# A change to a kernel

A Trainium2 kernel in raw Bass. Each change is traced through the code before it is run; then its result is given, and at the end why.

## The inputs

From the reference program:

~~~python
kernel_name = 'mk_perceiver_d2_seqx_r4_6f8087'
~~~

The reference program's inputs, by name, type and shape:

~~~text
x: float32 [64, 32, 256]
ctx_1024: float32 [64, 257, 256]
L0_xattn_Wq: float32 [256, 256]
L0_xattn_bq: float32 [256]
L0_xattn_Wk: float32 [256, 256]
L0_xattn_bk: float32 [256]
L0_xattn_Wv: float32 [256, 256]
L0_xattn_bv: float32 [256]
L0_xattn_Wo: float32 [256, 256]
L0_xattn_bo: float32 [256]
L0_attn_Wq: float32 [256, 256]
L0_attn_bq: float32 [256]
L0_attn_Wk: float32 [256, 256]
L0_attn_bk: float32 [256]
L0_attn_Wv: float32 [256, 256]
L0_attn_bv: float32 [256]
L0_attn_Wp: float32 [256, 256]
L0_attn_bp: float32 [256]
L0_ffn_router_w: float32 [32, 256]
L0_ffn_router_b: float32 [32]
L0_ffn_weights1: float32 [32, 256, 64]
L0_ffn_bias1: float32 [32, 64]
L0_ffn_weights2: float32 [32, 64, 256]
L0_ffn_bias2: float32 [32, 256]
L1_xattn_Wq: float32 [1024, 256]
L1_xattn_bq: float32 [1024]
L1_xattn_Wk: float32 [1024, 256]
L1_xattn_bk: float32 [1024]
L1_xattn_Wv: float32 [1024, 256]
L1_xattn_bv: float32 [1024]
L1_xattn_Wo: float32 [256, 1024]
L1_xattn_bo: float32 [256]
L1_attn_Wq: float32 [256, 256]
L1_attn_bq: float32 [256]
L1_attn_Wk: float32 [256, 256]
L1_attn_bk: float32 [256]
L1_attn_Wv: float32 [256, 256]
L1_attn_bv: float32 [256]
L1_attn_Wo: float32 [256, 256]
L1_attn_bo: float32 [256]
L1_ffn_gate_w: float32 [8, 256]
L1_ffn_gate_up_w: float32 [8, 2048, 256]
L1_ffn_down_w: float32 [8, 256, 1024]
~~~

## The kernel

This version passes the check below. Parts that the changes do not touch are left out, as marked.

~~~python
from contextlib import ExitStack
import numpy as np
import concourse.bass as bass
from concourse import mybir
F32 = mybir.dt.float32
U32 = mybir.dt.uint32
BF16 = mybir.dt.bfloat16
F32R = mybir.dt.float32r
ACT = mybir.ActivationFunctionType
ALU = mybir.AluOpType
AX = mybir.AxisListType
P = 128
D = 256
KT = D // P
B, L = 64, 32
TOK = B * L
TILES = TOK // P
BPT = P // L
CH = 512
PASSES = TOK // CH
TPC = CH // P
NH = 16
HD = D // NH
NEG = -1.0e30
EPS = 1e-5
PARTS = ((0, 0), (0, 1), (1, 0))
class Scope:
    def __init__(self, nc, ctx, tag):
        self.nc, self.ctx, self.tag, self.sems = nc, ctx, tag, []
        ctx.callback(self.free_semaphores)
    def sb(self, name, shape, dt=F32):
        return self.ctx.enter_context(self.nc.sbuf_tensor(f"{self.tag}_{name}", shape, dt))
    def ps(self, name, shape, dt=F32):
        return self.ctx.enter_context(self.nc.psum_tensor(f"{self.tag}_{name}", shape, dt))
    def sem(self, name):
        self.sems.append(self.nc.alloc_semaphore(name=f"{self.tag}_{name}"))
        return self.sems[-1]
    def free_semaphores(self):
        if self.sems:
            self.nc.clear_and_free_semaphores(self.sems)
            self.nc.all_engine_barrier()
class Carve:
    def __init__(self, region):
        self.region, self.at = region, 0
    def sb(self, name, shape, dt=F32):
        n = int(np.prod(shape[1:])) // (2 if dt is BF16 else 1)
        assert self.at + n <= self.region.shape[1], name
        v = self.region[0:shape[0], self.at:self.at + n]
        self.at += n
        if dt is not F32:
            v = v.bitcast(dt)
        if len(shape) == 2:
            return v
# ... lines 54 to 59 stand in the diff
    if not isinstance(value, int) or value > 0:
        eng.wait_ge(sem, value)
def take_wait(nc, g):
    nc.vector.memset(g["spare"][:, :], 0.0)
def pipelined(eng, steps):
    steps(0, None, 1)
    steps(1, 0, 2)
    with eng.Fori(2, PASSES - 1) as c:
        steps(c, c - 1, c + 1)
    steps(PASSES - 1, PASSES - 2, None)
    steps(None, PASSES - 1, None)
def first_then_loop(eng, n, body):
    body(0)
    with eng.Fori(1, n) as c:
        body(c)
def half(t, i, by):
    if isinstance(t, int):
        return (t // 2 + 1) * by
    return (t - i) * (by // 2) + by
def rope_tables():
    half = HD // 2
    inv = (1.0 / np.float32(10000.0) ** (np.arange(0, HD, 2, dtype=np.float32) / np.float32(HD))).astype(np.float32)
    freqs = np.arange(L, dtype=np.float32)[:, None] * inv[None, :]
    emb = np.concatenate((freqs, freqs), axis=-1)
    sign = np.where(np.arange(HD) < half, -1.0, 1.0).astype(np.float32)
    cos = np.cos(emb).astype(np.float32)
    sin = np.sin(emb).astype(np.float32) * sign[None, :]
    return np.tile(cos.T, (P // HD, 1)).copy(), np.tile(sin.T, (P // HD, 1)).copy()
def layer_norm_moments(nc, dve, X, c, s, buf, n=TPC, at=None):
    at = c if at is None else at
    for t in range(n):
        nc.vector.bn_stats(buf["st"][:, t, :], X[:, bass.ds(at * n + t, 1), :]).then_inc(s["st"], 1)
    dve.wait_ge(s["st"], c * n + n)
    take_wait(nc, s["g"])
    for t in range(n):
        nc.vector.bn_aggr(buf["mv"][:, t, :], buf["st"][:, t, :]).then_inc(s["mv"], 1)
def layer_norm_shift(nc, dve, c, s, buf, n=TPC):
    dve.wait_ge(s["rs"], c + 1)
    nc.vector.scalar_tensor_tensor(out=buf["nb"][:, 0:n], in0=buf["mv"][:, 0:n, 0], scalar=-1.0,
                                   in1=buf["rs"][:, 0:n], op0=ALU.mult, op1=ALU.mult).then_inc(s["nb"], 1)
def layer_norm_dve(nc, dve, X, c, s, buf, n=TPC):
    layer_norm_moments(nc, dve, X, c, s, buf, n)
    layer_norm_shift(nc, dve, c, s, buf, n)
def layer_norm_pool(nc, pool, c, s, buf, n=TPC):
    pool.wait_ge(s["mv"], c * n + n)
    nc.gpsimd.tensor_tensor(buf["ve"][:, 0:n], buf["mv"][:, 0:n, 1], s["g"]["eps"][:, 0:n], ALU.add).then_inc(s["ve"], 1)
    pool.wait_ge(s["ve"], c + 1)
    nc.gpsimd.tensor_tensor(buf["rs"][:, 0:n], buf["ve"][:, 0:n], buf["mhalf"][:, 0:n], ALU.pow).then_inc(s["rs"], 1)
def layer_norm_shift_pool(nc, pool, c, s, buf):
    pool.wait_ge(s["rs"], c + 1)
    nc.gpsimd.tensor_tensor(buf["mr"][:, :], buf["mv"][:, :, 0], buf["rs"][:, :], ALU.mult).then_inc(s["mr"], 1)
    pool.wait_ge(s["mr"], c + 1)
    nc.gpsimd.tensor_tensor(buf["nb"][:, :], s["g"]["zero"][:, :], buf["mr"][:, :], ALU.subtract).then_inc(s["nb"], 1)
def layer_norm_act(nc, act, X, XN, c, s, buf, xn_free, n=TPC, at=None):
    at = c if at is None else at
    act.wait_ge(s["nb"], c + 1)
    wait(act, xn_free, c)
    for t in range(n):
        nc.scalar.activation(XN[:, t, :], X[:, bass.ds(at * n + t, 1), :], ACT.Identity,
                             bias=buf["nb"][:, t:t + 1], scale=buf["rs"][:, t:t + 1]).then_inc(s["xn"], 1)
def layer_norm_buffers(a):
    return {"st": a.sb("ln_stats", [P, TPC, 6]), "mv": a.sb("ln_mean_var", [P, TPC, 2]),
            "ve": a.sb("ln_var_eps", [P, TPC]), "rs": a.sb("ln_rstd", [P, TPC]),
            "nb": a.sb("ln_shift", [P, TPC]), "mhalf": None}
def layer_norm_semaphores(a, g):
    return {"g": g, **{k: a.sem("ln_" + k) for k in ("st", "mv", "ve", "rs", "nb", "xn")}}
class Layer:
    def __init__(self, tag, first, causal, rope, ctx):
        self.tag, self.first, self.causal, self.rope, self.ctx = tag, first, causal, rope, ctx
# ... lines 129 to 139 left out
def small_attentions(nc, tag, X, g, dram, over_heads, layers, x_rest=None, slots=None, tables_of_next=None, cross_weights=None):
# ... lines 141 to 144 left out
    with ExitStack() as ctx:
        a = Scope(nc, ctx, tag)
        sb, ps, sem = a.sb, a.ps, a.sem
        for ly in layers:
            ly.w, ly.loads, ly.s_w = {}, [], sem(f"{ly.tag}_weights_loaded")
            for kind in "qkvo":
                ly.w[kind] = sb(f"{ly.tag}_w{kind}", [P, KT, D])
                ly.loads.append((ly.w[kind][:, :, :], dram[f"{ly.tag}_{kind}T"].rearrange("(k p) n -> p k n", p=P)))
# ... lines 153 to 181 left out
        S = sb("s", [P, TPC, NH, L])
# ... lines 183 to 205 left out
        pR = ps("psR", [P, 4, 512])
        pS = ps("psS", [P, 4, 512])
# ... lines 208 to 224 left out
        with nc.Block() as block:
            @block.sync
            def _(sp):
# ... lines 228 to 251 left out
            def _(pe):
                def turn(n, t):
                    pe.wait_ge(s["xn"], n.n * TPC + t + 1)
                    for k in range(KT):
                        mm = nc.tensor.transpose(pS[:, 1 + 2 * k, t * P:(t + 1) * P], XN[:, t, k * P:(k + 1) * P],
                                                 g["ident"][:, :])
# ... lines 258 to 371 left out
            def _(dve):
# ... lines 373 to 491 left out
            def _(act):
# ... lines 493 to 566 left out
            def _(pool):
# ... lines 568 to 629 left out
        self.iota, self.before = a.sb("iota", [P, NE0]), a.sb("before", [P, P])
# ... lines 631 to 640 left out
                      (self.tile_value[:, :], dram["tile_value"]), (self.pads[:, :], dram["pad_rows"])]
        self.all_loaded = 16 * len(self.loads)
    def begin(self, sp):
        for dst, src in self.loads:
            sp.dma_start(dst, src).then_inc(self.loaded, 16)
def routed_ffn0(nc, tag, X, g, dram, nxt, pre):
    with ExitStack() as ctx:
        a = Scope(nc, ctx, tag)
        sb, sem = a.sb, a.sem
        xr = nc.dram_tensor("x_rows0", (1 + TOK, D), F32, kind="Internal").ap()
        ys = nxt.y_slots
        XN = pre.xn
        RW, RB, IOTA, TRI, TN = pre.router, pre.bias, pre.iota, pre.before, pre.tile_no
        PB, YB = 6, 4
        N = TILES0 // 2
        W0 = sb("w_experts", [P, NE0, FW])
        E32 = sb("tile_expert", [1, TILES0], U32)
        ID = sb("token_of_slot", [P, TILES0], U32)
        HT = [sb(f"hidden_t{i}", [H0 + 1, 2, P]) for i in range(2)]
        ONE = sb("ones", [P, P])
        ZR = sb("zeros", [1, D])
        XTR = [sb(f"xt_routed{i}", [P, KT, CH]) for i in range(2)]
        LG = sb("logits", [P, TPC, NE0])
        M8 = sb("max8", [P, TPC, 8])
        I8 = sb("idx8", [P, TPC, 8], U32)
        IF = sb("idx", [P, TPC])
        OH = sb("onehot", [P, TILES, NE0])
        CP = sb("counted", [P, TILES + 1, NE0])
        RK = sb("rank_of", [P, TILES, NE0])
        SX = sb("rank_masked", [P, TILES, NE0])
        RO = sb("own_rank", [P, TILES])
        RH = sb("rank_high", [P, TILES])
        HI, LO = sb("rank_tile", [P, TILES]), sb("rank_row", [P, TILES])
        NT = sb("tiles_of", [P, 2, NE0])
        TB = sb("first_tile", [P, 6, NE0])
        TX = sb("first_tile_masked", [P, TILES, NE0])
        T0, TL = sb("first_tile_of", [P, TILES]), sb("tile_of", [P, TILES])
        OHP = sb("row_onehot", [P, TILES, P], BF16)
        OHT = sb("tile_onehot", [P, TILES, TILES0], BF16)
        VAL = sb("tile_onehot_values", [P, TILES, 2, TILES0], BF16)
        LF = sb("list_f", [P, 2, TILES0])
        PD = sb("pad_list", [P, TILES0])
        PF = sb("slot_f", [P, TILES])
        GE = sb("tile_past", [1, TILES0, NE0 - 1])
        EF = sb("tile_expert_f", [1, TILES0])
        ST = sb("ln_stats", [P, TILES, 6])
        MV = sb("ln_mean_var", [P, TILES, 2])
        VE, RS, NS = (sb("ln_" + k, [P, TILES]) for k in ("var_eps", "rstd", "shift"))
        EP, MH = sb("eps", [P, TILES]), sb("minus_half", [P, TILES])
        XS = [sb(f"xs{i}", [P, 2, D]) for i in range(PB)]
        W1 = [sb(f"w1_{i}", [P, 2, KT * H0 + 1]) for i in range(YB)]
        XT = [sb(f"xt{i}", [P, 2, KT, P]) for i in range(2)]
        Y = [sb(f"y{i}", [P, 2, D]) for i in range(YB)]
        GROUPS = ((0, TPC), (TPC, 2 * TPC), (2 * TPC, TILES))
        s_w0, s_one, s_zr, s_xd = sem("experts_loaded"), sem("ones_made"), sem("zeros_made"), sem("x_rows_stored")
        s_c, s_ms, s_mv, s_ve, s_rs, s_nb, s_xn = (sem(k) for k in (
            "constants", "ln_stats", "ln_moments", "ln_var_eps", "ln_rstd", "ln_shift", "xn"))
        s_xt, s_xte, s_lg = sem("x_routed_transposed"), sem("xt_routed_ready"), sem("logits")
        s_oh, s_rk, s_rd, s_st = sem("onehot"), sem("ranks"), sem("ranks_out"), sem("step")
        s_lo, s_ohp, s_oht, s_li = sem("rank_rows"), sem("row_onehots"), sem("tile_onehots"), sem("list")
        s_vp, s_vt = sem("row_values"), sem("tile_values")
        s_id, s_e, s_pos = sem("tokens_known"), sem("experts_known"), sem("slots_known")
        s_xs = [sem(f"rows_gathered{i}") for i in range(PB)]
        s_wc = sem("first_weights_copied")
        s_ys = [sem(f"y_stored{i}") for i in range(YB)]
        s_t, s_te, s_h, s_hr = sem("x_transposed"), sem("xt_ready"), sem("hidden"), sem("hidden_ready")
        s_y, s_ye = sem("y_projected"), sem("y_ready")
        bank = [a.ps(f"bank{i}", [P, 512]) for i in range(8)]
        pT = [[bank[2 * i + k] for k in range(KT)] for i in range(2)]
# ... lines 710 to 715 stand in the diff
        def own(c):
            return slice(c * TPC, (c + 1) * TPC)
        def uses(u, n):
            return u // n + 1
        with nc.Block() as block:
            @block.sync
            def _(sp):
                for q in range(0, NE0, NE0 // 4):
                    sp.dma_start(W0[:, q:q + NE0 // 4, :], dram["ffn0_w"][q:q + NE0 // 4].rearrange("e p n -> p e n")
                                 ).then_inc(s_w0, 16)
                sp.wait_ge(s_zr, 1)
                sp.dma_start(xr[0:1, :], ZR[:, :]).then_inc(s_xd, 16)
                rows = xr[1:1 + TOK, :].rearrange("(t p) d -> p t d", p=P)
                for c in range(PASSES):
                    sp.wait_ge(s_xn, c * TPC + TPC)
                    sp.dma_start(rows[:, own(c), :], XN[:, own(c), :]).then_inc(s_xd, 16)
                for u in range(N):
                    sp.wait_ge(s_ye, u + 1)
                    sp.dma_start(ys[2 * u * P:(2 * u + 2) * P, :].rearrange("(j p) d -> p j d", p=P), Y[u % YB][:, :, :]
                                 ).then_inc(s_ys[u % YB], 16)
                for i in range(YB):
                    sp.wait_ge(s_ys[i], 16 * len(range(i, N, YB)))
            @block.tensor
            def _(pe):
                def turn_routed(c):
                    wait(pe, s_xte, (c - 1) * KT)
                    for t in range(TPC):
                        pe.wait_ge(s_xn, c * TPC + t + 1)
                        for k in range(KT):
                            mm = nc.tensor.transpose(pT[c % 2][k][:, t * P:(t + 1) * P],
                                                     XN[:, c * TPC + t, k * P:(k + 1) * P], g["ident"][:, :])
                    mm.then_inc(s_xt, 1)
                def logits(c):
                    pe.wait_ge(s_xte, c * KT + KT)
                    wait(pe, s_oh, (c - 1) * TPC)
                    for t in range(TPC):
                        for k in range(KT):
                            mm = nc.tensor.matmul(pL[c % 2][:, t, :], XTR[c % 2][:, k, t * P:(t + 1) * P],
                                                  RW[:, k, :], start=(k == 0), stop=(k == KT - 1))
                    mm.then_inc(s_lg, 1)
                def ranks(c):
                    pe.wait_ge(s_oh, c * TPC + TPC)
                    wait(pe, s_rd, c - 1)
                    chosen = OH[:, own(c), :]
                    nc.tensor.matmul(pC[c % 2][:, 0], TRI[:, :], chosen, start=True, stop=True)
                    nc.tensor.matmul(pC[c % 2][:, 1], ONE[:, :], chosen, start=True, stop=True).then_inc(s_rk, 1)
                def token_list():
                    for t in range(TILES):
                        pe.wait_ge(s_vp, 1 if t < TILES - TPC else 2)
                        pe.wait_ge(s_vt, 1 if t < TILES - TPC else 2)
                        pe.wait_ge(s_ohp, t + 1)
                        mm = nc.tensor.matmul(pI[:, 0:2 * TILES0], OHP[:, t, :],
                                              VAL[:, t, :, :].rearrange("p n k -> p (n k)"), start=(t == 0),
                                              stop=(t == TILES - 1))
                    mm.then_inc(s_li, 1)
                def turn(u):
                    pe.wait_ge(s_xs[u % PB], 32 * uses(u, PB))
                    wait(pe, s_te, u - 1)
                    for j in range(2):
                        for k in range(KT):
                            mm = nc.tensor.transpose(pX[u % 2][:, j, k, :], XS[u % PB][:, j, k * P:(k + 1) * P],
                                                     g["ident"][:, :])
                    mm.then_inc(s_t, 1)
                def second_weights(t):
                    e = pe.value_load(E32[0:1, t:t + 1], min_val=0, max_val=NE0 - 1)
                    return W0[0:H0 + 1, :, :].rearrange("p e n -> p (e n)")[:, bass.ds(e * FW + (KT * H0 + 1), D)]
                def hidden(u):
                    pe.wait_ge(s_wc, u + 1)
                    pe.wait_ge(s_te, u + 1)
                    wait(pe, s_hr, u - 1)
                    for j in range(2):
                        for k in range(KT):
                            mm = nc.tensor.matmul(pH[u % 2][:, j, :], W1[u % YB][:, j, k * H0:(k + 1) * H0],
                                                  XT[u % 2][:, j, k, :], start=(k == 0), stop=(k == KT - 1))
                    mm.then_inc(s_h, 1)
                def out(u):
                    w2 = [second_weights(2 * u + j) for j in range(2)]
                    pe.wait_ge(s_hr, u + 1)
                    wait(pe, s_ye, u - 1)
                    for j in range(2):
                        mm = nc.tensor.matmul(pY[u % 2][:, j, :], HT[u % 2][:, j, :],
                                              w2[j],
# ... lines 798 to 803 stand in the diff
                    logits(c)
                    if c + 1 < PASSES:
                        turn_routed(c + 1)
# ... lines 807 to 813 stand in the diff
                for u in range(N + 2):
                    if u < N:
                        turn(u)
                    if 0 <= u - 1 < N:
                        hidden(u - 1)
                    if u >= 2:
                        out(u - 2)
            @block.vector
            def _(dve):
                count = [0]
                def step(ins):
                    count[0] += 1
                    ins.then_inc(s_st, 1)
                    dve.wait_ge(s_st, count[0])
                def route(c):
                    dve.wait_ge(s_lg, c + 1)
                    step(nc.vector.tensor_tensor(LG[:, :, :], pL[c % 2],
                                                 RB[:, :].unsqueeze(1).to_broadcast([P, TPC, NE0]), ALU.add))
                    for t in range(TPC):
                        ins = nc.vector.max(M8[:, t, :], LG[:, t, :])
                    step(ins)
                    for t in range(TPC):
                        ins = nc.vector.max_index(I8[:, t, :], M8[:, t, :], LG[:, t, :])
                    step(ins)
                    step(nc.vector.tensor_copy(IF[:, :], I8[:, :, 0]))
                    for t in range(TPC):
                        nc.vector.tensor_scalar(OH[:, c * TPC + t, :], IOTA[:, :], IF[:, t:t + 1], None,
                                                ALU.is_equal).then_inc(s_oh, 1)
                def counted(c):
                    dve.wait_ge(s_rk, c + 1)
                    for t in range(TPC):
                        n = c * TPC + t
                        step(nc.vector.tensor_tensor(CP[:, n + 1, :], CP[:, n, :], pC[c % 2][:, 1, t, :], ALU.add))
                    nc.vector.tensor_tensor(RK[:, own(c), :], pC[c % 2][:, 0], CP[:, own(c), :], ALU.add
                                            ).then_inc(s_rd, 1)
                def floor_of_tiles(part, whole, rows, shift):
                    step(nc.vector.tensor_scalar(part, rows, 1.0 / P, shift, ALU.mult, ALU.add))
                    step(nc.vector.tensor_scalar(whole, part, WHOLE, None, ALU.add))
                    step(nc.vector.tensor_scalar(whole, whole, -WHOLE, None, ALU.add))
                def own_rank(c):
                    dve.wait_ge(s_rd, c + 1)
                    step(nc.vector.tensor_tensor(SX[:, own(c), :], RK[:, own(c), :], OH[:, own(c), :], ALU.mult))
                    step(nc.vector.tensor_reduce(RO[:, own(c)], SX[:, own(c), :], AX.X, ALU.add))
                    floor_of_tiles(RH[:, own(c)], HI[:, own(c)], RO[:, own(c)], -ROUND)
                    nc.vector.scalar_tensor_tensor(out=LO[:, own(c)], in0=HI[:, own(c)], scalar=-float(P),
                                                   in1=RO[:, own(c)], op0=ALU.mult, op1=ALU.add).then_inc(s_lo, 1)
                def tiles_onehot(first, last):
                    n = last - first
                    step(nc.vector.tensor_tensor(TL[:, first:last], T0[:, first:last], HI[:, first:last], ALU.add))
                    nc.vector.tensor_tensor(OHT[:, first:last, :],
                                            TN[:, :].unsqueeze(1).to_broadcast([P, n, TILES0]),
                                            TL[:, first:last].unsqueeze(2).to_broadcast([P, n, TILES0]),
                                            ALU.is_equal).then_inc(s_oht, 1)
                    dve.wait_ge(s_oht, 1 if first == 0 else 2)
                    nc.vector.tensor_tensor(VAL[:, first:last, 1, :], OHT[:, first:last, :],
                                            pre.tile_value[:, first:last].unsqueeze(2).to_broadcast([P, n, TILES0]),
                                            ALU.mult).then_inc(s_vt, 1)
                def moments(n):
                    first, last = GROUPS[n]
                    for t in range(first, last):
                        nc.vector.bn_stats(ST[:, t, :], X[:, t, :]).then_inc(s_ms, 1)
                    dve.wait_ge(s_ms, last)
                    take_wait(nc, g)
                    for t in range(first, last):
                        nc.vector.bn_aggr(MV[:, t, :], ST[:, t, :]).then_inc(s_mv, 1)
                def shift(n):
                    group = slice(*GROUPS[n])
                    dve.wait_ge(s_rs, n + 1)
                    nc.vector.scalar_tensor_tensor(out=NS[:, group], in0=MV[:, group, 0], scalar=-1.0, in1=RS[:, group],
                                                   op0=ALU.mult, op1=ALU.mult).then_inc(s_nb, 1)
# ... lines 884 to 954 left out
            def _(act):
# ... lines 956 to 991 left out
            def _(pool):
# ... lines 993 to 1058 left out
def cross_attention(nc, tag, X, g, dram, w):
    with ExitStack() as ctx:
        a = Scope(nc, ctx, tag)
        sb, ps, sem = a.sb, a.ps, a.sem
# ... lines 1063 to 1102 left out
        pS = [ps(f"pS{j}", [P, 512]) for j in range(RT4)]
        pA = [ps(f"pA{j}", [P, 512]) for j in range(2)]
        pM = [ps(f"pM{j}", [P, 512]) for j in range(2)]
# ... lines 1106 to 1117 left out
        with nc.Block() as block:
            @block.sync
            def _(sp):
# ... lines 1121 to 1135 left out
            def _(pe):
# ... lines 1137 to 1141 left out
                def turn_x(c):
                    wait(pe, s_p, (c - 1) * XB * RT4 + XB * RT4)
                    for t in range(XTP):
                        pe.wait_ge(s["xn"], c * XTP + t + 1)
                        for k in range(KT):
                            mm = nc.tensor.transpose(pS[k][:, t * P:(t + 1) * P], XN[:, t, k * P:(k + 1) * P],
                                                     g["ident"][:, :])
# ... lines 1149 to 1186 left out
                def turn(c, b):
                    gb, i = c * XB + b, b % 2
                    wait(pe, s_plo, gb * KT)
                    for k in range(KT):
                        for t in range(RT4):
                            if k == 0:
                                pe.wait_ge(s_p, gb * RT4 + t + 1)
                            mm = nc.tensor.transpose(pA[k][:, t * P:(t + 1) * P], PRv[:, i, t, k * P:(k + 1) * P],
                                                     g["ident"][:, :])
# ... lines 1196 to 1269 left out
            def _(dve):
# ... lines 1271 to 1366 left out
            def _(act):
# ... lines 1368 to 1438 left out
            def _(pool):
# ... lines 1440 to 1483 left out
NE1 = 8
# ... lines 1485 to 1487 left out
SLOT_TILES = (TOP * TOK + NE1 * (P - 1)) // P
XE1 = D + 4
class SlotTables:
    def __init__(self, nc, a, XP, dram, out):
        self.xr = nc.dram_tensor("x_rows", (1 + TOK, XE1), F32, kind="Internal").ap()
        self.router = a.sb("router_w", [P, KT, NE1])
        self.before = a.sb("before", [P, P])
        self.iota = a.sb("iota", [P, NE1])
# ... lines 1496 to 1501 left out
        self.loads = [(self.router[:, :, :], dram["ffn1_rT"].rearrange("(k p) n -> p k n", p=P)),
                      (self.before[:, :], dram["before"]), (self.iota[:, :], dram["iota32"][:, 0:NE1]),
# ... lines 1504 to 1516 left out
        sp.dma_start(self.xr[0:1, :], zeros[0:1, :]).then_inc(self.zeroed, 16)
        sp.dma_start(self.out[0:P, :], zeros[:, 0:D]).then_inc(self.zeroed, 16)
def routed_ffn1(nc, tag, XP, g, dram, out, pre):
    with ExitStack() as ctx:
        a = Scope(nc, ctx, tag)
        sb, ps, sem = a.sb, a.ps, a.sem
        X = XP[:, :, 0:D]
        DW, W1, E0 = (XP[:, :, D + n] for n in range(3))
        RING = 4
        WR = [sb(f"w_gate_up{i}", [P, KT, 2 * F1]) for i in range(RING)]
        WD = sb("w_down", [P, NE1, FT1 * D])
        carve = Carve(sb("routing", [P, 10240]))
        XF = XP[:, :, :].rearrange("p t d -> p (t d)")
        XS = XF[:, 3 * F1:3 * F1 + 2 * XE1].rearrange("p (i d) -> p i d", i=2)
        LI = sb("token_of_slot", [P, SLOT_TILES], U32)
        E32 = sb("tile_expert", [1, SLOT_TILES], U32)
        EF = sb("tile_expert_f", [P, SLOT_TILES])
        PN = pre.partition_no
        xr = pre.xr
        s_wd = sem("down_weights_loaded")
        s_xs = [sem(f"rows_gathered{i}") for i in range(2)]
        def gather(pool, t):
            pool.indirect_dma_start(XS[:, t % 2, :], None, xr, bass.IndirectOffsetOnAxis(ap=LI[:, t:t + 1], axis=0)
                                    ).then_inc(s_xs[t % 2], 16)
        with ExitStack() as ctx2:
            a2 = Scope(nc, ctx2, tag + "r")
            XT = [carve.sb(f"xt{i}", [P, KT, CH]) for i in range(2)]
            ST = carve.sb("ln_stats", [P, TILES, 6])
            MV = carve.sb("ln_mean_var", [P, TILES, 2])
            VE = carve.sb("ln_var_eps", [P, TILES])
            RS = carve.sb("ln_rstd", [P, TILES])
            NB = carve.sb("ln_shift", [P, TILES])
            EPS_ = carve.sb("eps", [P, TILES])
            MHALF = carve.sb("minus_half", [P, TILES])
            LG = carve.sb("logits", [P, TILES, NE1])
            M8 = carve.sb("max8", [P, TILES, 8])
            I8 = carve.sb("idx8", [P, TILES, 8], U32)
            IX = carve.sb("idx", [P, TILES, TOP])
            OH = carve.sb("onehots", [P, TOP, TILES, NE1])
            CN = carve.sb("chosen", [P, TILES, NE1])
            CP = carve.sb("counted", [P, TILES + 1, NE1])
            NT = carve.sb("tiles_of", [P, 2, NE1])
            TB = carve.sb("first_tile", [P, 4, NE1])
            SL = carve.sb("rank_of", [P, TILES, NE1])
            SX = carve.sb("rank_masked", [P, TOP, TILES, NE1])
            RO = carve.sb("own_rank", [P, TOP, TILES])
            RH = carve.sb("rank_high", [P, TOP, TILES])
            HI, LO = carve.sb("rank_tile", [P, TOP, TILES]), carve.sb("rank_row", [P, TOP, TILES])
            TX = carve.sb("first_tile_masked", [P, TOP, TILES, NE1])
            T0, TL = carve.sb("first_tile_of", [P, TOP, TILES]), carve.sb("tile_of", [P, TOP, TILES])
            OHP = carve.sb("row_onehot", [P, TOP, TILES, P], BF16)
            OHT = carve.sb("tile_onehot", [P, TOP, TILES, SLOT_TILES], BF16)
            VAL = carve.sb("tile_onehot_values", [P, TOP, TILES, 2, SLOT_TILES], BF16)
            LF = carve.sb("list_f", [P, 2, SLOT_TILES])
            EX = carve.sb("exp2", [P, TILES])
            E1 = carve.sb("exp_sum", [P, TILES])
            DF = carve.sb("diff", [P, TILES])
            GE = carve.sb("tile_past", [P, SLOT_TILES, NE1 - 1])
            WT = carve.sb("weights", [P, TILES])
            ONE = carve.sb("ones", [P, P])
            s_c, s_st, s_mv, s_ve, s_rs, s_nb = (a2.sem("constants"), a2.sem("ln_stats"), a2.sem("ln_moments"),
                                                 a2.sem("ln_var_eps"), a2.sem("ln_rstd"), a2.sem("ln_shift"))
            s_xn, s_xt, s_xte = a2.sem("xn"), a2.sem("x_transposed"), a2.sem("xt_ready")
            s_lg, s_lgo, s_step = a2.sem("logits"), a2.sem("logits_out"), a2.sem("step")
            s_df, s_ex, s_cn, s_rk, s_rd = (a2.sem("diff"), a2.sem("exp2"), a2.sem("chosen"), a2.sem("ranks"),
                                            a2.sem("ranks_out"))
            s_wt, s_e, s_xd = a2.sem("weights_known"), a2.sem("tiles_known"), a2.sem("x_rows_stored")
            s_lo, s_ohp, s_oht = a2.sem("rank_rows"), a2.sem("row_onehots"), a2.sem("tile_onehots")
            s_ohd, s_vp, s_vt = a2.sem("second_row_onehots"), a2.sem("row_values"), a2.sem("tile_values")
# ... lines 1586 to 1593 stand in the diff
                @block.sync
                def _(sp):
                    for e in range(NE1):
                        sp.dma_start(WD[:, e, :].rearrange("p (f n) -> p f n", f=FT1),
                                     dram["ffn1_d"][e].rearrange("(f p) n -> p f n", p=P)).then_inc(s_wd, 16)
                    rows = xr[1:1 + TOK, :].rearrange("(t p) d -> p t d", p=P)
                    for c in range(PASSES):
                        sp.wait_ge(s_xn, c * TPC + TPC)
                        sp.wait_ge(s_wt, c + 1)
                        sp.dma_start(rows[:, own(c), :], XP[:, own(c), :]).then_inc(s_xd, 16)
                @block.tensor
                def _(pe):
                    def turn(c):
                        wait(pe, s_xte, (c - 1) * KT)
                        for t in range(TPC):
                            pe.wait_ge(s_xn, c * TPC + t + 1)
                            for k in range(KT):
                                mm = nc.tensor.transpose(pT[c % 2][k][:, t * P:(t + 1) * P],
                                                         X[:, c * TPC + t, k * P:(k + 1) * P], g["ident"][:, :])
                        mm.then_inc(s_xt, 1)
                    def logits(c):
                        pe.wait_ge(s_xte, c * KT + KT)
                        wait(pe, s_lgo, c - 1)
                        for t in range(TPC):
                            for k in range(KT):
                                mm = nc.tensor.matmul(pL[c % 2][:, t, :], XT[c % 2][:, k, t * P:(t + 1) * P],
                                                      pre.router[:, k, :], start=(k == 0), stop=(k == KT - 1))
                        mm.then_inc(s_lg, 1)
                    def ranks(c):
                        pe.wait_ge(s_cn, c + 1)
                        wait(pe, s_rd, c - 1)
                        nc.tensor.matmul(pC[c % 2][:, 0], pre.before[:, :], CN[:, own(c), :], start=True, stop=True)
                        nc.tensor.matmul(pC[c % 2][:, 1], ONE[:, :], CN[:, own(c), :], start=True, stop=True
                                         ).then_inc(s_rk, 1)
                    def token_list():
                        for i in range(TOP):
                            pe.wait_ge(s_vp, i + 1)
                            pe.wait_ge(s_vt, i + 1)
                            for t in range(TILES):
                                pe.wait_ge(s_ohp if i == 0 else s_ohd, t + 1)
                                mm = nc.tensor.matmul(pT[0][0][:, 0:2 * SLOT_TILES], OHP[:, i, t, :],
                                                      VAL[:, i, t].rearrange("p n k -> p (n k)"),
# ... lines 1636 to 1648 stand in the diff
                    def step(ins):
                        count[0] += 1
                        ins.then_inc(s_step, 1)
                        dve.wait_ge(s_step, count[0])
                    def moments(first, last):
                        for t in range(first, last):
                            nc.vector.bn_stats(ST[:, t, :], X[:, t, :]).then_inc(s_st, 1)
                        dve.wait_ge(s_st, last)
                        take_wait(nc, g)
                        for t in range(first, last):
                            nc.vector.bn_aggr(MV[:, t, :], ST[:, t, :]).then_inc(s_mv, 1)
                    def shift(group, first, last):
                        dve.wait_ge(s_rs, group)
                        nc.vector.scalar_tensor_tensor(out=NB[:, first:last], in0=MV[:, first:last, 0], scalar=-1.0,
                                                       in1=RS[:, first:last], op0=ALU.mult, op1=ALU.mult
                                                       ).then_inc(s_nb, 1)
                    def route(c):
                        dve.wait_ge(s_lg, c + 1)
                        nc.vector.tensor_copy(LG[:, own(c), :], pL[c % 2][:, :, :]).then_inc(s_lgo, 1)
                        dve.wait_ge(s_lgo, c + 1)
                        for t in range(c * TPC, c * TPC + TPC):
                            ins = nc.vector.max(M8[:, t, :], LG[:, t, :])
                        step(ins)
                        for t in range(c * TPC, c * TPC + TPC):
                            ins = nc.vector.max_index(I8[:, t, :], M8[:, t, :], LG[:, t, :])
                        step(ins)
                        nc.vector.tensor_tensor(DF[:, own(c)], M8[:, own(c), 1], M8[:, own(c), 0], ALU.subtract
                                                ).then_inc(s_df, 1)
                        step(nc.vector.tensor_copy(IX[:, own(c), :], I8[:, own(c), 0:TOP]))
                        for i in range(TOP):
                            ins = nc.vector.tensor_tensor(OH[:, i, own(c), :],
                                                          pre.iota[:, :].unsqueeze(1).to_broadcast([P, TPC, NE1]),
                                                          IX[:, own(c), i].unsqueeze(2).to_broadcast([P, TPC, NE1]),
                                                          ALU.is_equal)
                        step(ins)
                        nc.vector.tensor_tensor(CN[:, own(c), :], OH[:, 0, own(c)], OH[:, 1, own(c)], ALU.add
                                                ).then_inc(s_cn, 1)
                    def weights(c):
                        nc.vector.tensor_copy(E0[:, own(c)], IX[:, own(c), 0])
                        dve.wait_ge(s_ex, c + 1)
                        step(nc.vector.tensor_scalar(E1[:, own(c)], EX[:, own(c)], 1.0, None, ALU.add))
                        step(nc.vector.reciprocal(WT[:, own(c)], E1[:, own(c)]))
                        step(nc.vector.tensor_tensor(W1[:, own(c)], WT[:, own(c)], EX[:, own(c)], ALU.mult))
                        nc.vector.tensor_tensor(DW[:, own(c)], WT[:, own(c)], W1[:, own(c)], ALU.subtract
                                                ).then_inc(s_wt, 1)
                    def floor_of_tiles(part, whole, rows, shift):
                        step(nc.vector.tensor_scalar(part, rows, 1.0 / P, shift, ALU.mult, ALU.add))
                        step(nc.vector.tensor_scalar(whole, part, WHOLE, None, ALU.add))
                        step(nc.vector.tensor_scalar(whole, whole, -WHOLE, None, ALU.add))
                    def own_ranks(c):
                        dve.wait_ge(s_rk, c + 1)
                        for t in range(TPC):
                            n = c * TPC + t
                            step(nc.vector.tensor_tensor(CP[:, n + 1, :], CP[:, n, :], pC[c % 2][:, 1, t, :], ALU.add))
                        nc.vector.tensor_tensor(SL[:, own(c), :], pC[c % 2][:, 0], CP[:, own(c), :], ALU.add
                                                ).then_inc(s_rd, 1)
                        dve.wait_ge(s_rd, c + 1)
                        for i in range(TOP):
                            ins = nc.vector.tensor_tensor(SX[:, i, own(c)], SL[:, own(c), :], OH[:, i, own(c)], ALU.mult)
                        step(ins)
                        for i in range(TOP):
                            ins = nc.vector.tensor_reduce(RO[:, i, own(c)], SX[:, i, own(c)], AX.X, ALU.add)
                        step(ins)
                        floor_of_tiles(RH[:, :, own(c)], HI[:, :, own(c)], RO[:, :, own(c)], -ROUND)
                        nc.vector.scalar_tensor_tensor(out=LO[:, :, own(c)], in0=HI[:, :, own(c)], scalar=-float(P),
                                                       in1=RO[:, :, own(c)], op0=ALU.mult, op1=ALU.add).then_inc(s_lo, 1)
                        dve.wait_ge(s_lo, c + 1)
                        for t in range(c * TPC, c * TPC + TPC):
                            nc.vector.tensor_scalar(OHP[:, 1, t, :], pre.rows[:, :], LO[:, 1, t:t + 1], None,
# ... lines 1718 to 1733 left out
                    step(nc.vector.tensor_copy(TB[:, 0, 1:NE1], NT[:, 1, 0:NE1 - 1]))
                    for n in range(3):
                        d = 1 << n
                        nc.vector.tensor_copy(TB[:, n + 1, 0:d], TB[:, n, 0:d])
                        step(nc.vector.tensor_tensor(TB[:, n + 1, d:NE1], TB[:, n, d:NE1], TB[:, n, 0:NE1 - d],
                                                     ALU.add))
                    first = TB[:, 3, :]
                    for i in range(TOP):
                        ins = nc.vector.tensor_tensor(TX[:, i], first.unsqueeze(1).to_broadcast([P, TILES, NE1]),
# ... lines 1743 to 1762 left out
                    step(nc.vector.tensor_tensor(
                        GE[:, :, :], pre.tile_no[:, :].unsqueeze(2).to_broadcast([P, SLOT_TILES, NE1 - 1]),
                        first[:, 1:NE1].unsqueeze(1).to_broadcast([P, SLOT_TILES, NE1 - 1]), ALU.is_ge))
# ... lines 1766 to 1769 left out
                def _(act):
# ... lines 1771 to 1796 left out
                def _(pool):
# ... lines 1798 to 1820 left out
        with ExitStack() as ctx2:
            a2 = Scope(nc, ctx2, tag + "e")
            HT = XF[:, 0:2 * F1].rearrange("p (i f) -> p i f", i=2)
            XST = XF[:, 3 * F1 + 2 * XE1:3 * F1 + 2 * XE1 + 2 * D].rearrange("p (i k t) -> p i k t", i=2, k=KT)
            Y = a2.sb("y", [P, 2, D])
            WP = a2.sb("weight_part", [P, SLOT_TILES])
            WS = a2.sb("slot_weight", [P, SLOT_TILES])
            PR = a2.sb("pad_row", [P, SLOT_TILES])
            ID = a2.sb("rows", [P, SLOT_TILES], U32)
            s_ys = a2.sem("y_added")
            s_pr, s_id, s_wp, s_ws = a2.sem("pad_row"), a2.sem("row_known"), a2.sem("weight_part"), a2.sem("slot_weight")
            s_t, s_te = a2.sem("x_transposed"), a2.sem("xt_ready")
            s_g, s_u, s_ge, s_h = a2.sem("gate"), a2.sem("up"), a2.sem("gelu"), a2.sem("hidden")
            s_y, s_ye = a2.sem("down"), a2.sem("y_ready")
            s_wr = [a2.sem(f"gate_up_loaded{i}") for i in range(RING)]
            pX = a2.ps("pX", [P, KT, P])
            pG = [a2.ps(f"pG{j}", [P, 512]) for j in range(2)]
            pU = [a2.ps(f"pU{j}", [P, 512]) for j in range(2)]
            pY = a2.ps("pY", [P, D])
# ... lines 1840 to 1854 left out
            with nc.Block() as block:
                @block.sync
                def _(sp):
                    def step(t, r):
                        wait(sp, s_u, 2 * t - 2 * RING + 2)
                        e = sp.value_load(E32[0:1, bass.ds(t, 1)], min_val=0, max_val=NE1 - 1)
# ... lines 1861 to 1864 left out
                def _(pe):
                    def turn(t, i):
                        pe.wait_ge(s_xs[i], half(t, i, 16))
                        wait(pe, s_te, t)
                        for k in range(KT):
                            mm = nc.tensor.transpose(pX[:, k, :], XS[:, i, k * P:(k + 1) * P], g["ident"][:, :])
                        mm.then_inc(s_t, 1)
                    def gate_up(t, r):
                        pe.wait_ge(s_wr[r], loaded(t, r))
                        pe.wait_ge(s_te, t + 1)
                        for n in range(2):
                            for bank, off, done in ((pG, 0, s_g), (pU, F1, s_u)):
                                wait(pe, s_ge if bank is pG else s_h, 2 * t + n - 1)
                                for f in range(FT1 // 2):
                                    at = off + (n * (FT1 // 2) + f) * P
                                    for k in range(KT):
                                        mm = nc.tensor.matmul(bank[n][:, f * P:(f + 1) * P], WR[r][:, k, at:at + P],
                                                              XST[:, r % 2, k, :], start=(k == 0), stop=(k == KT - 1))
                                mm.then_inc(done, 1)
                    def down(t, i):
                        e = pe.value_load(E32[0:1, bass.ds(t, 1)], min_val=0, max_val=NE1 - 1)
# ... lines 1886 to 1900 left out
                    pe.wait_ge(s_wd, 16 * NE1)
# ... lines 1902 to 1904 left out
                def _(act):
# ... lines 1906 to 1914 left out
                def _(pool):
# ... lines 1916 to 1932 left out
                def _(dve):
# ... lines 1934 to 1967 left out
def load_phase(nc, dram, X, g):
    x = dram["x"].rearrange("(t p) d -> p t d", p=P)
    loads = [(X[:, 0:TPC, :], x[:, 0:TPC, :])]
    loads += [(g["ident"][:, :], dram["ident"])]
    with nc.Block() as block:
        @block.sync
        def _(sp):
# ... lines 1975 to 1978 left out
        def _(pool):
# ... lines 1980 to 1982 left out
def build_program(nc, dram, out):
    with ExitStack() as ctx:
# ... lines 1985 to 1987 left out
        shapes = {"ident": [P, P], "mhalf": [P, TPC], "zero": [P, TPC], "eps": [P, TPC], "spare": [P, 1]}
        g = {name: a.sb(name, shape) for name, shape in shapes.items()}
        g.update(loaded=a.sem("loaded"), x_rest=a.sem("x_rest_loaded"), made=a.sem("made"))
        load_phase(nc, dram, X, g)
        x = dram["x"].rearrange("(t p) d -> p t d", p=P)
        with ExitStack() as ctx2:
            a2 = Scope(nc, ctx2, "L1w")
            w = CrossWeights(a2, dram)
            tables = RouterTables(a2.sem, w.mixed[:, :, :, :].rearrange("p k h t -> p (k h t)")[:, FT * D:], dram)
# ... lines 1997 to 2004 left out
def lay_out(inputs):
# ... lines 2006 to 2008 left out
    for tag, (pre, wo, bo) in SMALL.items():
        for kind in "qkv":
            arr[f"{tag}_{kind}T"] = f[f"{pre}W{kind}"].T
# ... lines 2012 to 2044 left out
    arr.update(ident=np.eye(P, dtype=np.float32), cos=cos, sin=sin,
# ... lines 2046 to 2062 left out
~~~

## The check

Each version is built for the chip and then run in the instruction-level simulator with its race detector on. The run must end, and the outputs must be finite and agree with the reference within bounds. A version can fail by a data race, a semaphore race, a deadlock, NaN or inf, wrong values, a read of memory that it has not written, or a refusal by the build. The simulator fills memory that was never written with NaN and refuses most reads of bytes that still belong to an earlier tile.

## Change 1, to the kernel above

~~~diff
--- before.py
+++ after.py
@@ -54,6 +54,9 @@
         names = "abcd"[:len(shape) - 1]
         return v.rearrange(f"p ({' '.join(names)}) -> p {' '.join(names)}",
                            **{k: size for k, size in zip(names, shape[1:])})
+def keep_busy(nc, g, spare, n):
+    for _ in range(n):
+        nc.tensor.matmul(spare, g["ident"][:, :], g["ident"][:, :], start=True, stop=True)
 def is_first(c):
     return isinstance(c, int) and c == 0
 def wait(eng, sem, value):
@@ -710,6 +713,8 @@
         pL = [bank[4 + i][:, 0:TPC * NE0].rearrange("p (t e) -> p t e", t=TPC) for i in range(2)]
         pC = [bank[6 + i][:, 0:2 * TPC * NE0].rearrange("p (n t e) -> p n t e", n=2, t=TPC) for i in range(2)]
         pI = bank[0]
+        spare = bank[7][:, 3 * P:4 * P]
+        spare_late = bank[4][:, 3 * P:4 * P]
         pX = [bank[1 + i][:, :].rearrange("p (j k t) -> p j k t", j=2, k=KT) for i in range(2)]
         pH = [bank[3 + i][0:H0, 0:2 * P].rearrange("p (j t) -> p j t", j=2) for i in range(2)]
         pY = [bank[5 + i][:, :].rearrange("p (j d) -> p j d", j=2) for i in range(2)]
@@ -798,6 +803,7 @@
                                               start=True, stop=True)
                     mm.then_inc(s_y, 1)
                 pe.wait_ge(pre.loaded, pre.all_loaded)
+                keep_busy(nc, g, spare, 16)
                 pe.wait_ge(s_one, 1)
                 turn_routed(0)
                 for c in range(PASSES):
@@ -807,7 +813,9 @@
                     if c > 0:
                         ranks(c - 1)
                 ranks(PASSES - 1)
+                keep_busy(nc, g, spare_late, 24)
                 token_list()
+                keep_busy(nc, g, spare_late, 12)
                 pe.wait_ge(s_rd, PASSES)
                 pe.wait_ge(s_e, 1)
                 pe.wait_ge(s_w0, 64)
@@ -1586,8 +1594,11 @@
             s_li, s_id = a2.sem("list"), a2.sem("tokens_known")
             GROUPS = ((0, TPC), (TPC, 2 * TPC), (2 * TPC, TILES))
             pT = [[a2.ps(f"pT{i}{k}", [P, 512]) for k in range(KT)] for i in range(2)]
-            pL = [a2.ps(f"pL{i}", [P, TPC, NE1]) for i in range(2)]
-            pC = [a2.ps(f"pC{i}", [P, 2, TPC, NE1]) for i in range(2)]
+            logit_bank = [a2.ps(f"pL{i}", [P, 512]) for i in range(2)]
+            count_bank = [a2.ps(f"pC{i}", [P, 512]) for i in range(2)]
+            pL = [b[:, 0:TPC * NE1].rearrange("p (t e) -> p t e", t=TPC) for b in logit_bank]
+            pC = [b[:, 0:2 * TPC * NE1].rearrange("p (n t e) -> p n t e", n=2, t=TPC) for b in count_bank]
+            spare, spare_late = (b[:, 3 * P:4 * P] for b in (count_bank[1], logit_bank[0]))
             def own(c):
                 return slice(c * TPC, (c + 1) * TPC)
             with nc.Block() as block:
@@ -1636,13 +1647,16 @@
                                                       start=(i == 0 and t == 0), stop=(i == TOP - 1 and t == TILES - 1))
                         mm.then_inc(s_li, 1)
                     pe.wait_ge(pre.loaded, pre.all_loaded)
+                    keep_busy(nc, g, spare, 16)
                     turn(0)
                     for c in range(PASSES):
                         logits(c)
                         if c + 1 < PASSES:
                             turn(c + 1)
                         ranks(c)
+                    keep_busy(nc, g, spare_late, 20)
                     token_list()
+                    keep_busy(nc, g, spare_late, 12)
                 @block.vector
                 def _(dve):
                     count = [0]
~~~

### Trace

1. Hunks in order.
   - `keep_busy(nc, g, spare, n)` is new: n fp32 matmuls of `g["ident"]` by itself into `spare`, each `start=True, stop=True`, with no increment and no wait.
   - ffn0 names: `spare` = `bank[7]` columns 384..511, `spare_late` = `bank[4]` columns 384..511.
   - ffn0 PE: 16 matmuls after the `pre.loaded` wait, 24 after `ranks(PASSES - 1)`, 12 after `token_list()`.
   - ffn1 PSUM: `pL` and `pC` become views of four `[P, 512]` tensors; `spare` lies in `count_bank[1]`, `spare_late` in `logit_bank[0]`, both at columns 384..511.
   - ffn1 PE: 16 matmuls after `pre.loaded`, 20 after the pass loop, 12 after `token_list()`.

2. Operands of `keep_busy`. `ident` is `[P, P]` fp32, so K=128, M=128, N=128, and the output is `[128, 128]` fp32, 512 bytes inside one 2 KiB bank. Both inputs are in SBUF at partition 0 and the output is in PSUM, which is where TensorE must write. Who writes `ident` before the read? `load_phase` lists `(g["ident"][:, :], dram["ident"])`, and that block precedes all others. Transposes in `small_attentions`, before ffn0, read the same buffer. Products of an identity are finite.

3. Does `spare` overlap live columns in ffn0? `pC[1]` takes columns 0..8*NE0-1 of `bank[7]`. NE0's definition is not printed. `TB` has 6 planes there, against 4 for NE1 = 8, whose loop `for n in range(3)` fills planes 1..3. Six planes suit five doublings, so NE0 is at most 32: `pC[1]` ends at or before column 255 and `pL[0]` (4*NE0) at or before column 127. Columns 384..511 are clear of both. `pH[1]` takes `bank[4]` columns 0..255, also clear.

4. First ffn0 burst, `bank[7]`. Could another engine be in that bank? PE stands before `turn_routed(0)`. Inside the block, `pC[1]` is read only in `counted(1)` after `s_rk >= 2`, which comes from PE's later `ranks(1)`. MATMULs start and complete in program order (the Trainium skill's TensorE page), so the increment in `ranks(1)` fires after all 16 fillers. DVE therefore cannot enter bank 7 while they run.

   What about the previous phase's readers of the same physical bank? PE now writes sooner than before, without `s_xn`. The previous phase's `Scope` registers `free_semaphores` first in its `ExitStack`, so it runs last, and it ends in `nc.all_engine_barrier()`. ffn0's fillers come after that barrier. The code inside the barrier is not printed; resetting the scope's semaphores already requires the old waits to be over.

5. Middle ffn0 burst, 24 matmuls into `bank[4]`. This is the riskier place, because `bank[4]` holds `pL[0]`, which DVE reads in `route`. PASSES = 2048/512 = 4, so `pL[0]` serves c = 0 and 2. PE reaches the burst after `ranks(3)`, which begins `pe.wait_ge(s_oh, c * TPC + TPC)`, or 16. Those increments come from the `OH` writes, four per `route`, so 16 is met only when `route(3)` has issued its last and it has completed.

   Is DVE's read in `route(2)` complete by then? It is `step(nc.vector.tensor_tensor(LG..., pL[c % 2], ...))`, and `step` waits on its own increment before DVE goes on. So the read is done before even the first `OH` of c = 2, and no reader of bank 4 remains. `route(3)` reads `pL[1]` in `bank[5]`, likewise complete.

6. Accumulation bits. A `start=True` matmul clears has_written over the whole 2 KiB bank in the quadrants written (the Trainium skill's PSUM page). Is any group open in bank 4 or 7 then?
   - First burst: nothing has started.
   - Second burst: every `logits` group closed at k = KT-1 before it, and `ranks` uses single-matmul groups in banks 6 and 7.
   - The long group is `token_list`, `start=(t == 0)` to `stop=(t == TILES - 1)`, into `pI = bank[0]`. The fillers stand before and after it, never between its matmuls, and in another bank.
   - Data in columns 0..383 is not touched by a clear in any case.

7. Last ffn0 burst, 12 into `bank[4]`. The next use of that bank is `hidden(1)` into `pH[1]`, with `start=(k == 0)`, on the same queue. The reader of `pH[1]` needs an `s_h` increment attached to a later matmul, which completes after the fillers. `bank[0]`, being evacuated after `s_li`, is a different bank, and banks 6 and 7, from which `counted(3)` may still be reading, are not touched. The existing `pe.wait_ge(s_rd, PASSES)` stays before the `u` loop. That closes bank 4.

8. ffn1 PSUM space. `pT` is 4 tensors of 2048 bytes = 8192; the logit banks add 2 x 2048 = 4096; the count banks 4096; total 16384, exactly 16 KiB per partition. Is any PSUM held outside? The printed lines from the head of `routed_ffn1` down to this scope call no `ps`, and the unprinted pieces of `SlotTables` and `build_program` sit in scopes whose visible allocations are SBUF. `routed_ffn0` takes 8 full banks and `cross_attention` takes RT4+2+2 banks within their own contexts, where RT4 = 4 would also make eight. With ffn0's eight, no outer PSUM tensor can be live there. The second ffn1 scope opens only after `ctx2` of the first has closed. The sum fits with nothing over.

9. ffn1 views. `pL` is columns 0..31 seen as `[P, 4, 8]`, `pC` columns 0..63 seen as `[P, 2, 4, 8]`. Uses are `pL[c % 2][:, t, :]`, `pL[c % 2][:, :, :]`, `pC[c % 2][:, 0]`, `pC[c % 2][:, 1]` and `pC[c % 2][:, 1, t, :]`. All index an access pattern of the same rank as before, and ffn0 already indexes rearranged views this way. The generator yields two values for two names: `spare` from `count_bank[1]`, `spare_late` from `logit_bank[0]`.

10. ffn1 first burst, count bank 1. Its first reader is `own_ranks(1)`, behind `s_rk >= 2` from `ranks(1)`, later on the PE queue. The preceding phase's scope ends in a barrier as in step 4. No conflict follows.

11. ffn1 second burst, logit bank 0. The loop's last trip runs `logits(3)`, then `ranks(3)` with `pe.wait_ge(s_cn, c + 1)`, or 4. `CN` for c = 3 is issued in `route(3)`. The bank-0 read in `route(2)` is `tensor_copy(LG..., pL[0])` with `s_lgo`, and DVE waits `s_lgo >= 3` right after it. So `s_cn = 4` implies that the read has finished. The wait of `logits(3)`, `s_lgo >= 2`, would not cover that read by itself; `ranks(3)` stands between it and the burst, and its wait does.

12. ffn1 last burst has no increment and ends PE's block. Could the next scope's `pX`, `pG`, `pU` or `pY` collide? Each consumer there waits for an increment on a later PE matmul (`s_t`, `s_g`, `s_u`, `s_y`), and completion in program order puts the 12 fillers first. Clearing semaphores does not concern them, as they carry none. `token_list`'s `s_li` stays on its own last matmul.

13. Weighing. No semaphore count changes, no read of spare columns exists, and no open group shares a filler bank. The riskiest access is the second burst in each FFN, into the bank of `pL[0]`; it is closed by `pe.wait_ge(s_oh, 16)` in ffn0 and `pe.wait_ge(s_cn, 4)` in ffn1. The remaining doubt is a phase boundary or PSUM holder in unprinted lines. The forecast is that this version passes.

Verdict before the run: it passes the check (chance of passing: 92 in 100).

### Result

The version passed the check. It also gave the right result on a Trainium2 chip.

## Why change 1 passed

A near version failed with a data race:

~~~text
PsumBankConflict: PSUM bank conflict (core 0): DVE READ(L0f_bank7) and the earlier PE WRITE(L0f_bank7) both use PSUM bank 7, partitions 0-31, and nothing orders them: the earlier instruction is PE instruction #1904 and engine DVE is only synchronized with PE instructions through #1900.
Prior Instruction I-3772 :  PE Matmult out=[dt.float32@L0f_bank7_set+384:[[512, 128], [1, 128]]] in=[dt.float32@all_ident_set:[[128, 128], [1, 128]], dt.float32@all_ident_set:[[128, 128], [1, 128]]] start_tensor_calc=True stop_tensor_calc=True tile_size=(128, 128) tile_position=(0, 0) 
[cut]
~~~

From that version to this one:

~~~diff
--- before.py
+++ after.py
@@ -715,4 +715,5 @@
         pI = bank[0]
         spare = bank[7][:, 3 * P:4 * P]
+        spare_late = bank[4][:, 3 * P:4 * P]
         pX = [bank[1 + i][:, :].rearrange("p (j k t) -> p j k t", j=2, k=KT) for i in range(2)]
         pH = [bank[3 + i][0:H0, 0:2 * P].rearrange("p (j t) -> p j t", j=2) for i in range(2)]
@@ -807,5 +808,4 @@
                 turn_routed(0)
                 for c in range(PASSES):
-                    keep_busy(nc, g, spare, 4)
                     logits(c)
                     if c + 1 < PASSES:
@@ -813,9 +813,8 @@
                     if c > 0:
                         ranks(c - 1)
-                keep_busy(nc, g, spare, 4)
                 ranks(PASSES - 1)
-                keep_busy(nc, g, spare, 24)
+                keep_busy(nc, g, spare_late, 24)
                 token_list()
-                keep_busy(nc, g, spare, 12)
+                keep_busy(nc, g, spare_late, 12)
                 pe.wait_ge(s_rd, PASSES)
                 pe.wait_ge(s_e, 1)
@@ -1596,8 +1595,9 @@
             GROUPS = ((0, TPC), (TPC, 2 * TPC), (2 * TPC, TILES))
             pT = [[a2.ps(f"pT{i}{k}", [P, 512]) for k in range(KT)] for i in range(2)]
-            pL = [a2.ps(f"pL{i}", [P, TPC, NE1]) for i in range(2)]
+            logit_bank = [a2.ps(f"pL{i}", [P, 512]) for i in range(2)]
             count_bank = [a2.ps(f"pC{i}", [P, 512]) for i in range(2)]
+            pL = [b[:, 0:TPC * NE1].rearrange("p (t e) -> p t e", t=TPC) for b in logit_bank]
             pC = [b[:, 0:2 * TPC * NE1].rearrange("p (n t e) -> p n t e", n=2, t=TPC) for b in count_bank]
-            spare = count_bank[1][:, 3 * P:4 * P]
+            spare, spare_late = (b[:, 3 * P:4 * P] for b in (count_bank[1], logit_bank[0]))
             def own(c):
                 return slice(c * TPC, (c + 1) * TPC)
@@ -1651,12 +1651,11 @@
                     turn(0)
                     for c in range(PASSES):
-                        keep_busy(nc, g, spare, 4)
                         logits(c)
                         if c + 1 < PASSES:
                             turn(c + 1)
                         ranks(c)
-                    keep_busy(nc, g, spare, 20)
+                    keep_busy(nc, g, spare_late, 20)
                     token_list()
-                    keep_busy(nc, g, spare, 12)
+                    keep_busy(nc, g, spare_late, 12)
                 @block.vector
                 def _(dve):
~~~

The easiest break is a filler burst placed while DVE still reads the filler's bank. The fillers carry no wait, so against a DVE read that may still be in progress only an earlier PE wait can protect them.

After `ranks(PASSES - 1)`, DVE may still be in `counted(3)`, reading `pC[1]` in `bank[7]`. No PE wait before the 24-filler burst covers that read. The first that implies it is inside `token_list`: `s_vp` at 1 needs `s_oht` at 1, from the `OHT` write in `tiles_onehot(0, TILES - TPC)`, which DVE issues after `counted(3)`. This version sends both late bursts to `spare_late = bank[4][:, 3 * P:4 * P]`. The last `pL[0]` read, in `route(2)`, is complete by then: `step` waits on it, and `ranks(3)` waits for `s_oh` at 16. In ffn1 `s_cn` at 4 does the same. The 16 early fillers in `bank[7]` precede `ranks(1)`, whose increment admits the first reader.

The near version put fillers in `bank[7]` inside the loop and after the last `ranks`. Its message shows a DVE read of `L0f_bank7` against PE #1904, columns from 384, with DVE synchronized through #1900. Likely #1900 is the `ranks(1)` matmul and #1904 the last of four loop fillers.

The deciding rule is in the message and the Trainium skill's PSUM page: conflict goes by bank and quadrant, so disjoint columns do not help. The ffn1 counterpart of the race is not run.

The trace in hindsight. The forecast was right. Step 5 decided it: it closes `bank[4]` through `s_oh` at 16. Step 7 is false where it says that `counted(3)` may still be reading banks 6 and 7 at the last burst: `token_list` has by then waited for `s_vt` at 2, which implies that `counted(3)` is done. That danger belongs to the 24-filler burst before `token_list`; step 7's conclusion stands.

Step 4 is false where it says "`pC[1]` is read only in `counted(1)`": with PASSES = 4, `pC[c % 2]` is `pC[1]` for c = 1 and 3. Its conclusion stands, since `counted(1)` is the first reader and follows all 16 early fillers.

Step 3 inferred NE0 at most 32 from the planes of `TB`. Step 8 supposed RT4 = 4 and relied on unprinted holders. Steps 4 and 10 rested on the barrier at the phase boundary. The pass settles the simulator's doubts on PSUM space and boundaries; the separate chip run gave the right result.

To carry over. When filler matmuls without waits are added to spare columns of a PSUM bank, find the last read of anything in that bank and the earlier PE wait that implies its completion; also check that the next reader's increment comes after the fillers.
